# A change to a kernel

A Trainium2 kernel in raw Bass. Each change is traced through the code before it is run; then its result is given, and at the end why.

## The inputs

From the reference program:

~~~python
kernel_name = 'mk_seq_preln_d2_jaxref_r4_c2e89f'
~~~

The reference program's inputs, by name, type and shape:

~~~text
L0_attn_x: float32 [4, 1024, 256]
L0_attn_w_qkv: float32 [768, 256]
L0_attn_w_swiglu: float32 [512, 256]
L0_attn_w_out: float32 [256, 256]
L0_ffn_wqkv: float32 [2, 256, 1536]
L0_ffn_q_scale: float32 [2, 64]
L0_ffn_k_scale: float32 [2, 64]
L0_ffn_wo: float32 [2, 512, 256]
L0_ffn_ln_g: float32 [2, 256]
L0_ffn_ln_b: float32 [2, 256]
L0_ffn_w1: float32 [2, 256, 1364]
L0_ffn_b1: float32 [2, 1364]
L0_ffn_w2: float32 [2, 682, 256]
L0_ffn_b2: float32 [2, 256]
L1_attn_w_qkvw: float32 [256, 1024]
L1_attn_w_out: float32 [256, 256]
L1_ffn_w_gate: float32 [704, 256]
L1_ffn_w_up: float32 [704, 256]
L1_ffn_w_down: float32 [256, 704]
~~~

## The kernel

This version passes the check below. Parts that the changes do not touch are left out, as marked.

~~~python
from contextlib import ExitStack
import numpy as np
import concourse.bass as bass
from concourse import mybir
F32 = mybir.dt.float32
BF16 = mybir.dt.bfloat16
I32 = mybir.dt.int32
ALU = mybir.AluOpType
ACT = mybir.ActivationFunctionType
AX_X = mybir.AxisListType.X
P = 128
B = 4
T = 8
D = 256
KD = D // P
HEADS, DH = 8, 64
INNER = HEADS * DH
HID = 682
HC = 6
LAYERS = 2
# ... lines 21 to 24 left out
GROUPS = 2 * G4
# ... lines 26 to 29 left out
FF = 704
QB = 16
MASKED = -1e30
# ... lines 33 to 38 stand in the diff
        return None
    return t * (B * per) + ((s - lag) * per + done)
def wait(eng, sem, value):
    if value is not None:
        eng.wait_ge(sem, value)
def hold(eng, sem, value, held):
    wait(eng, sem, value)
# ... lines 46 to 69 stand in the diff
            return ctx.enter_context(nc.sbuf_tensor(name, shape, dt))
        def sem(name):
            return ctx.enter_context(nc.semaphore(name))
        bank = [ctx.enter_context(nc.psum_tensor(f"bank{i}", [P, 512], F32)) for i in range(8)]
        X = sb("X", [P, T, B, D])
        F = sb("F", [P, 2, T, B, D])
        F0, F1 = F[:, 0], F[:, 1]
# ... lines 77 to 81 left out
        arena = sb("arena", [P, ARENA])
        def lay(at):
            def take(*shape):
                nonlocal at
                n = int(np.prod(shape))
                v = arena[:, at:at + n]
                at += n
                assert at <= ARENA, at
                if len(shape) == 1:
                    return v
                names = "abcdef"[:len(shape)]
                return v.rearrange(f"p ({' '.join(names)}) -> p {' '.join(names)}",
                                   **{k: m for k, m in zip(names, shape)})
            return take
        take = lay(ARENA - 10366)
# ... lines 97 to 105 left out
        take = lay(0)
# ... lines 107 to 112 left out
        kT, vr = take(B, 4, 2 * P), take(B, 2, INNER)
# ... lines 114 to 118 left out
        on, oT = take(INNER), take(4, P)
        hss, hrn = take(2, 16), take(2, 16)
        nmx, sm, rsm = take(2, 2), take(2, HEADS), take(HEADS)
        take = lay(2 * 3 * INNER + 4 * D + 2 * 2 * HID + HC * D + 4 + 2 * HC + D + 4 * DH + B * D +
                   4 * T * DH + 3 * D // 2 + B * 4 * 2 * P + B * 2 * INNER + 4 * 2 * P)
# ... lines 124 to 129 stand in the diff
        prodD, prodP = take(2, 2, I4, 64), take(2, 2, I4, 64)
        sc4 = take(I4, I4, C4)
        sm4, o4, ow4 = take(8, 2, C4), take(8, 2, 64), take(8, 2, 64)
        mx4 = take(I4, C4)
        oT4 = take(4, 2, 8, 16)
        st4, mv4, rs4 = take(B, 6), take(B, 2), take(B, 2)
# ... lines 136 to 153 stand in the diff
        (s1_ss, s1_re, s1_rr, s1_w, s1_kv, s1_cum, s1_acc_ok, s1_d, s1_y_ok, s1_yps, s1_yT_ok) = (
            sem(f"s1_{x}") for x in ("ss", "re", "rr", "w", "kv", "cum", "acc", "d", "y", "yps", "yT"))
        (s1_ug, s1_tg_ok, s1_t2, s1_sg_ok, s1_sps, s1_sT_ok, s1_out, s1_x, s1_st2, s1_mv2, s1_ve2, s1_rs2, s1_f) = (
            sem(f"s1_{x}") for x in ("ug", "tg", "t2", "sg", "sps", "sT", "out", "x", "st2", "mv2", "ve2", "rs2", "f"))
        lw_in, mw_in, rot_ok = sem("lw_in"), sem("mw_in"), sem("rot_ok")
        s2_in = [sem(f"s2_in{s}") for s in range(B)]
        (s2_hps, s2_hT_ok, s2_q, s2_k, s2_v, s2_sq, s2_vr, s2_rot, s2_ss, s2_mx, s2_rn, s2_add, s2_qk) = (
            sem(f"s2_{x}") for x in ("hps", "hT", "q", "k", "v", "sq", "vr", "rot", "ss", "mx", "rn", "add", "qk"))
        (s2_qps, s2_qT, s2_kps, s2_kT, s2_s, s2_max, s2_p, s2_pps, s2_pT, s2_o, s2_rsm, s2_on, s2_ops, s2_oT,
         s2_y, s2_f) = (sem(f"s2_{x}") for x in ("qps", "qT", "kps", "kT", "s", "max", "p", "pps", "pT", "o",
                                                  "rsm", "on", "ops", "oT", "y", "f"))
        (s3_in, s3_st, s3_mv, s3_ve, s3_rs, s3_hn_ok, s3_hps, s3_hT_ok, s3_ag, s3_gg, s3_hh, s3_y, s3_b2, s3_f) = (
            sem(f"s3_{x}") for x in ("in", "st", "mv", "ve", "rs", "hn", "hps", "hT", "ag", "gg", "hh", "y", "b2", "f"))
        w4_in, w5_in, x_out, held = sem("w4_in"), sem("w5_in"), sem("x_out"), sem("held")
        (s4_x2, s4_st, s4_mv, s4_ve, s4_rs, s4_h, s4_hps, s4_hT, s4_w, s4_wq, s4_qD, s4_qP, s4_s, s4_max,
         s4_sub, s4_e, s4_sum, s4_rcp) = (sem(f"s4_{x}") for x in (
             "x2", "st", "mv", "ve", "rs", "h", "hps", "hT", "w", "wq", "qD", "qP", "s", "max", "sub", "e",
# ... lines 171 to 176 stand in the diff
        (s5_xps, s5_xT, s5_gu, s5_tg, s5_t2, s5_hh, s5_hmx, s5_hsc, s5_hn, s5_hp, s5_hr, s5_hq, s5_hbps, s5_haps,
         s5_hbT, s5_haT, s5_y, s5_x) = (sem(f"s5_{x}") for x in (
             "xps", "xT", "gu", "tg", "t2", "hh", "hmx", "hsc", "hn", "hp", "hr", "hq", "hbps", "haps", "hbT",
# ... lines 180 to 188 left out
        def used4(ring, n, A, V, k):
            def before(at, A, V):
                return [x for x in ring[:at] if (A if x[0] == "q" else V) and (ring.index(x) - k) % 2 == 0]
            mine, step = before(k, A, V), n
            if not mine:
                if isinstance(n, int) and n == 0:
                    return None
                mine, step = before(len(ring), True, not isinstance(n, int) or n > 1), n - 1
            kind, u = mine[-1]
            return (s4_s, 8 * step + (u + 1)) if kind == "q" else (s4_o, 8 * step + (u + 1 - 8))
        def products_qk(eng, ring, prod, ready, n, A, V, u):
# ... lines 200 to 203 left out
            eng.tensor_tensor(prod[:, at], QK[:, I, pos, 0].unsqueeze(2).broadcast_to([P, 2, I4, 64]),
                              QK[:, :, pos, 1].unsqueeze(1).broadcast_to([P, 2, I4, 64]), ALU.mult).then_inc(ready, 1)
        def products_pv(eng, ring, prod, ready, n, A, V, u):
            use = used4(ring, n, A, V, ring.index(("v", u)))
            if use is not None:
                eng.wait_ge(*use)
# ... lines 210 to 218 left out
        def _(sp):
            for dst, src in ((s1_wqkv, io["s1_wqkv"]), (s1_wug, io["s1_wug"]), (s1_wo, io["s1_wo"])):
                sp.dma_start(dst, src).then_inc(w1_in, 16)
            for dst, src in ((ident, io["ident"]), (tri, io["tri"])):
                sp.dma_start(dst[:], src).then_inc(c_in, 16)
            xt = io["x"].rearrange("b (t p) d -> p t b d", p=P)
            sp.dma_start(X[:, 0], xt[:, 0]).then_inc(x_in, 16)
            for t in range(1, T):
                sp.wait_ge(x_in, 16 * t)
                sp.dma_start(X[:, t], xt[:, t]).then_inc(x_in, 16)
            sp.dma_start(maskb, io["mask"]).then_inc(c_rot, 16)
            def attention_weights(l):
                for dst, src in ((wqkv, io["wqkv"][l]), (wo, io["wo"][l]), (qks, io["qks"][l]), (rotA, io["rotA"]),
                                 (rotB, io["rotB"])):
                    sp.dma_start(dst, src).then_inc(lw_in, 16)
            def mlp_weights(l):
                for dst, src in ((w1, "w1"), (w2, "w2"), (lng, "ln"), (b1s, "b1"), (b2s, "b2")):
                    sp.dma_start(dst, io[src][l]).then_inc(mw_in, 16)
            def stage(l, t, s):
                if not (isinstance(t, int) and t == 0):
                    sp.wait_ge(s2_hps, ordinal(t, s, B, done=1) + l * (B * T))
                sp.dma_start(hs[:, s, 0:P], F0[:, t, s, 0:P]).then_inc(s2_in[s], 16)
                sp.dma_start(hs[1:P, s, P:D], F0[0:P - 1, t, s, P:D]).then_inc(s2_in[s], 16)
                prev = io["zero"] if isinstance(t, int) and t == 0 else F0[P - 1:P, t - 1, s, P:D]
                sp.dma_start(hs[0:1, s, P:D], prev).then_inc(s2_in[s], 16)
            def stage3(l, t):
                if not (isinstance(t, int) and t == 0):
                    sp.wait_ge(s3_hn_ok, t + l * T)
                sp.dma_start(hs[:, :, 0:P], F1[:, t, :, 0:P]).then_inc(s3_in, 16)
                sp.dma_start(hs[1:P, :, P:D], F1[0:P - 1, t, :, P:D]).then_inc(s3_in, 16)
                if isinstance(t, int) and t == 0:
                    for s in range(B):
                        sp.dma_start(hs[0:1, s, P:D], io["zero"]).then_inc(s3_in, 16)
                else:
# ... lines 253 to 258 stand in the diff
                else:
                    sp.wait_ge(s3_hn_ok, l * T)
                    sp.wait_ge(s3_f, (l - 1) * T + 2)
                for s in range(B):
# ... lines 263 to 269 stand in the diff
                    for s in range(B):
                        stage(l, t, s)
                sp.wait_ge(s2_hps, (l + 1) * (B * T))
                sp.wait_ge(s2_f, l * (B * T) + B)
                stage3(l, 0)
                sp.wait_ge(s2_f, (l + 1) * (B * T))
                if l + 1 < LAYERS:
                    attention_weights(l + 1)
                else:
# ... lines 279 to 289 stand in the diff
                sp.dma_start(ot[:, t], X[:, t]).then_inc(x_out, 16)
            sp.wait_ge(x_out, 16 * T)
        @block.tensor
        def _(pe):
# ... lines 294 to 296 left out
            def turn(dst, src):
                pe.transpose(dst[:, 0:P], src[:, 0:P], ident[:])
# ... lines 299 to 340 left out
            def s2(l, t, s):
# ... lines 342 to 439 left out
            def turn3(l, t):
                pe.wait_ge(s3_hn_ok, t + (l * T + 1))
                for k in range(KD):
                    for s in range(B):
                        mm = pe.transpose(bank[k][:, s * P:(s + 1) * P], s3_hn[:, s, k * P:(k + 1) * P], ident[:])
                mm.then_inc(s3_hps, 1)
            def s3(l, t, last):
# ... lines 447 to 454 left out
                def down(j):
                    n = min(P, HID - j * P)
                    pe.wait_ge(s3_hh, (t + l * T) * HC + (j + 1))
# ... lines 458 to 466 left out
                for j in range(HC):
                    if j == 0 and not (isinstance(t, int) and t == 0):
                        pe.wait_ge(s3_f, t + (l * T + 1))
                    down(j) if j < HC - 2 else None
                    if j + 2 < HC:
                        hidden(j + 2)
                if not last:
                    turn3(l, t + 1)
                down(HC - 2)
                down(HC - 1)
            pe.wait_ge(s1_f, B * T)
            pe.wait_ge(c_rot, 16)
# ... lines 479 to 485 stand in the diff
                    s3(l, t, False)
                s3(l, T - 1, True)
# ... lines 488 to 494 left out
            def project4(m, v):
                if at_least(8 * m + v, 2):
                    pe.wait_ge(s4_wq, 8 * m + (v - 1))
                pos = m % G4
                q = 0 if isinstance(m, int) and m < G4 else 1
                cols = slice(256 * pos, 256 * pos + 256) if isinstance(m, int) else bass.ds(pos * 256, 256)
# ... lines 501 to 505 left out
                mm.then_inc(s4_w, 1)
            def sums4(n, u):
                src, at, ready = product4(n, u)
# ... lines 509 to 532 left out
            def s4(n, A, C, W):
                if C:
                    turn_o(n - 2)
                if W:
                    project4(n + 1, 0)
                if A:
                    sums4(n, 0)
                if W:
                    project4(n + 1, 1)
                if C:
                    out4(n - 2, 0)
                if A:
                    sums4(n, 1)
                if W:
                    project4(n + 1, 2)
                if C:
                    out4(n - 2, 1)
                for u, ws in ((2, (3, 4)), (3, (5,)), (4, (6,)), (5, (7,)), (6, ()), (7, ())):
                    if A:
                        sums4(n, u)
                    for v in ws if W else ():
                        project4(n + 1, v)
# ... lines 555 to 563 left out
            s4(0, A=True, C=False, W=True)
            s4(1, A=True, C=False, W=True)
            s4(2, A=True, C=True, W=True)
            with pe.Fori(3, GROUPS - 1) as n:
# ... lines 568 to 585 stand in the diff
                c, d = back(t, s, 3)
                if valid(c, d):
                    wait(pe, s5_xT, ordinal(c, d, done=1))
                    wait(pe, s5_hh, ordinal(c, d, 2, done=1))
                    o = 3 * (d % 2)
                    for dst, w, lo, m in ((bank[o][:], wg5, 0, 512), (bank[o + 2][:, 0:FF - 512], wg5, 512, FF - 512),
                                          (bank[o + 1][:], wu5, 0, 512),
                                          (bank[o + 2][:, FF - 512:2 * (FF - 512)], wu5, 512, FF - 512)):
# ... lines 594 to 620 left out
        def _(act):
            def s1(t, s):
                c, d = back(t, s, 5)
                if valid(c, d):
                    wait(act, s1_yps, ordinal(c, d, done=1))
                    act.copy(s1_yT, bank[6][:, 0:D].rearrange("p (k n) -> p k n", k=2)).then_inc(s1_yT_ok, 1)
# ... lines 627 to 651 left out
            def s2(l, t, s):
# ... lines 653 to 665 left out
                if valid(*o):
                    act.wait_ge(s2_ops, ordinal(*o, done=1) + L)
                    act.copy(oT, bank[3][:].rearrange("p (k n) -> p k n", k=4)).then_inc(s2_oT, 1)
                if valid(*n):
                    act.wait_ge(s2_hps, ordinal(*n, done=1) + L)
                    act.copy(s2_hT, bank[3][:, 0:D].rearrange("p (k n) -> p k n", k=2)).then_inc(s2_hT_ok, 1)
# ... lines 672 to 689 left out
                if valid(*n):
                    a, b = n
                    act.wait_ge(s2_v, ordinal(a, b, done=1) + L)
                    act.copy(vr[:, b, a % 2, :], bank[2][:]).then_inc(s2_vr, 1)
# ... lines 694 to 699 left out
            def turn3(l, t):
                act.wait_ge(s3_hps, t + (l * T + 1))
                if isinstance(t, int) and t == 0:
                    act.wait_ge(mw_in, 80 * l + 80)
                for k in range(KD):
                    i = act.activation(s3_hT[:, k], bank[k][:], ACT.Identity, scale=lng[:, 0, k:k + 1],
                                       bias=lng[:, 1, k:k + 1])
                i.then_inc(s3_hT_ok, 1)
            def s3(l, t, last):
                for j in range(HC):
                    n = min(P, HID - j * P)
                    act.wait_ge(s3_ag, (t + l * T) * HC + (j + 1))
                    if j >= 2 or not (isinstance(t, int) and t == 0):
                        act.wait_ge(s3_hh, (t + l * T) * HC + (j - 1))
                    act.activation(gg[0:n, j % 2], bank[3 + 2 * (j % 2)][0:n, :], ACT.Gelu,
                                   bias=b1s[0:n, 1, j:j + 1]).then_inc(s3_gg, 1)
# ... lines 716 to 722 stand in the diff
                s3(l, T - 1, True)
            def turn4(t):
                act.wait_ge(s4_hps, t + 1)
                for s in range(B):
                    i = act.copy(hT4[:, s // 2, :, 2 * t:2 * t + 2, s % 2],
# ... lines 728 to 730 left out
            def keep4(m, v):
                act.wait_ge(s4_w, 8 * m + (v + 1))
                if at_least(m, G4):
                    act.wait_ge(s4_ow, m - (G4 - 1))
                act.copy(QK[:, 2 * v:2 * v + 2, m % G4].rearrange("p i z e -> p i (z e)"),
                         bank[6 + v % 2][:].rearrange("p (i e) -> p i e", i=2)).then_inc(s4_wq, 1)
# ... lines 737 to 740 left out
            def s4(n, A, V, C, W):
                if V:
                    exp4(n - 1, 6)
                    exp4(n - 1, 7)
                if W:
                    keep4(n + 1, 0)
                if C:
                    act.wait_ge(s4_ops, n - 1)
                    for z in range(2):
                        for bb in range(2):
                            i = act.copy(oT4[:, :, bb, 4 * z:4 * z + 4].rearrange("p m i r -> p i r m"),
                                         bank[4 + z][:].rearrange("p (i b r m) -> p b i r m", i=4, b=2, m=4)[:, bb])
                    i.then_inc(s4_oT, 1)
                for u, ws in enumerate(((1,), (2, 3), (4,), (5,), (6,), (7,))):
                    if A:
                        exp4(n, u)
                    for v in ws if W else ():
                        keep4(n + 1, v)
# ... lines 759 to 764 left out
            s4(0, A=True, V=False, C=False, W=True)
            s4(1, A=True, V=True, C=False, W=True)
            s4(2, A=True, V=True, C=True, W=True)
            with act.Fori(3, GROUPS - 1) as n:
# ... lines 769 to 783 stand in the diff
                    wait(act, s5_hbps, ordinal(a, b, done=1))
                    wait(act, s5_y, ordinal(a, b, 1, done=1))
                    act.copy(hT5[:, 4], bank[6][:, D:D + P])
                    act.copy(hT5[0:FF - 5 * P, 5], bank[6][0:FF - 5 * P, D + P:D + 2 * P]).then_inc(s5_hbT, 1)
                    wait(act, s5_haps, ordinal(a, b, done=1))
                    act.copy(hT5[:, 0:4], bank[7][:].rearrange("p (j n) -> p j n", j=4)).then_inc(s5_haT, 1)
                a, b = back(t, s, 2)
                if valid(a, b):
                    wait(act, s5_xps, ordinal(a, b, done=1))
                    act.copy(xT5, bank[6][:, 0:D].rearrange("p (k n) -> p k n", k=2)).then_inc(s5_xT, 1)
                c, d = back(t, s, 3)
                if valid(c, d):
# ... lines 796 to 799 left out
                    act.activation(tg5[:, 512:FF], bank[o + 2][:, 0:FF - 512], ACT.Tanh, scale=0.5).then_inc(s5_tg, 1)
            tiles(act, 6, s5)
        @block.vector
        def _(dve):
            def s1(t, s):
                a, b = back(t, s, 1)
                if valid(a, b):
# ... lines 807 to 809 left out
                    dve.tensor_scalar(s1_hn[:, b % 2], X[:, a, b], mv[:, b % 2, 0:1], rs[:, b % 2, 3:4],
                                      ALU.subtract, ALU.mult).then_inc(s1_hn_ok, 1)
                    dve.tensor_scalar(s1_h[:, b % 2], X[:, a, b], mv[:, b % 2, 0:1], rs[:, b % 2, 1:2],
                                      ALU.subtract, ALU.mult).then_inc(s1_h_ok, 1)
                a, b = back(t, s, 4)
                if valid(a, b):
                    wait(dve, s1_cum, ordinal(a, b, done=1))
                    dve.tensor_scalar(s1_den, bank[4][:, 0:D], 1e-6, None, ALU.add).then_inc(s1_d, 1)
                    wait(dve, s1_d, ordinal(a, b, per=3, done=1))
                    dve.scalar_tensor_tensor(s1_den, s1_e[:, b % 2], 1.0, s1_den, ALU.add, ALU.mult).then_inc(s1_d, 1)
                    wait(dve, s1_d, ordinal(a, b, per=3, done=2))
                    dve.reciprocal(s1_rec, s1_den).then_inc(s1_d, 1)
# ... lines 822 to 860 left out
            def s2(l, t, s):
# ... lines 862 to 874 left out
                if valid(*o):
# ... lines 876 to 880 left out
                    dve.tensor_tensor(on.rearrange("p (h d) -> p h d", h=HEADS),
                                      bank[7][:].rearrange("p (h d) -> p h d", h=HEADS),
                                      rsm.unsqueeze(2).broadcast_to([P, HEADS, DH]), ALU.mult).then_inc(s2_on, 1)
# ... lines 884 to 886 left out
                if valid(*o):
                    a, b = o
                    dve.wait_ge(s2_y, ordinal(a, b, done=1) + L)
                    dve.tensor_tensor(F1[:, a, b], bank[7][:, 0:D], F0[:, a, b], ALU.add).then_inc(s2_f, 1)
# ... lines 891 to 895 left out
                if valid(*n):
# ... lines 897 to 905 left out
                    dve.tensor_reduce(hss[:, b % 2], sq.rearrange("p (h d) -> p h d", d=DH), AX_X,
                                      ALU.add).then_inc(s2_ss, 1)
                if valid(*m):
                    keep_p(2)
                if valid(*n):
                    a, b = n
                    dve.wait_ge(s2_ss, ordinal(a, b, done=1) + L)
                    for j in range(2):
                        src = bank[j][:].rearrange("p (h two d) -> p h two d", two=2, d=DH // 2)
                        dst = qkB[:, j * INNER:(j + 1) * INNER].rearrange("p (h two d) -> p h two d", two=2, d=DH // 2)
# ... lines 916 to 922 left out
            def norm3(l, t):
                dve.wait_ge(s3_in, (t + l * T) * 96 + 96)
                for s in range(B):
                    for k in range(2):
                        i = dve.bn_stats(st3[:, s, 6 * k:6 * k + 6], hs[:, s, k * P:(k + 1) * P])
                i.then_inc(s3_st, 1)
                hold(dve, s3_st, t + (l * T + 1), held)
                for s in range(B):
                    i = dve.bn_aggr(mv3[:, s], st3[:, s])
                i.then_inc(s3_mv, 1)
                dve.wait_ge(s3_rs, t + (l * T + 1))
                if not (isinstance(t, int) and t == 0):
                    dve.wait_ge(s3_hps, t + l * T)
# ... lines 936 to 941 stand in the diff
                    dve.wait_ge(s3_gg, (t + l * T) * HC + (j + 1))
                    if j == 0 and not (isinstance(t, int) and t == 0):
                        dve.wait_ge(s3_y, t + l * T)
                    dve.scalar_tensor_tensor(hh[0:n, j], bank[2 + 2 * (j % 2)][0:n, :], b1s[0:n, 0, j:j + 1],
# ... lines 946 to 951 stand in the diff
                    i = dve.tensor_tensor(F0[:, t, 2 * h:2 * h + 2], bank[6 + h][:].rearrange("p (s d) -> p s d", s=2),
                                          F0[:, t, 2 * h:2 * h + 2], ALU.add)
# ... lines 954 to 960 stand in the diff
                s3(l, T - 1, True)
            dve.wait_ge(s3_f, LAYERS * T + 1)
            for t in range(T):
                dve.tensor_tensor(X[:, t], X[:, t], F0[:, t], ALU.add).then_inc(s4_x2, 1)
            dve.wait_ge(s4_x2, T)
            def norm4(t):
                if valid(t, 0):
                    if at_least(t, 1):
                        hold(dve, s4_mv, t, held)
# ... lines 970 to 972 left out
                if at_least(t, 1):
# ... lines 974 to 976 left out
                    for s in range(B):
                        i = dve.tensor_scalar(h4[:, s], X[:, t - 1, s], mv4[:, s, 0:1], rs4[:, s, 1:2],
                                              ALU.subtract, ALU.mult)
                    i.then_inc(s4_h, 1)
                if valid(t, 0):
                    if at_least(t, 1):
                        dve.wait_ge(s4_h, t)
                    hold(dve, s4_st, t + 1, held)
                    for s in range(B):
                        i = dve.bn_aggr(mv4[:, s], st4[:, s])
                    i.then_inc(s4_mv, 1)
            norm4(0)
            norm4(1)
            with dve.Fori(2, T) as t:
                norm4(t)
            norm4(T)
            def max4(n, u):
                dve.wait_ge(s4_s, 8 * n + (u + 1))
                dve.tensor_reduce(mx4[:, 2 * u:2 * u + 2], bank[u % 2][:].rearrange(
                    "p (i j c) -> p i c j", i=2, j=I4), AX_X, ALU.max).then_inc(s4_max, 1)
            def sub4(n, u, V):
# ... lines 998 to 1001 left out
                dve.tensor_tensor(sc4[:, 2 * u:2 * u + 2], bank[u % 2][:].rearrange("p (i j c) -> p i j c", i=2, j=I4),
                                  mx4[:, 2 * u:2 * u + 2].unsqueeze(2).broadcast_to([P, 2, I4, C4]),
                                  ALU.subtract).then_inc(s4_sub, 1)
            def values4(m, u):
                dve.wait_ge(*value4(m, u)[2])
                src, at, _ = value4(m, u)
                dve.tensor_reduce(o4[:, (2 * u) % 8:(2 * u) % 8 + 2, u // 4], src[:, at].rearrange("p i j e -> p i e j"),
                                  AX_X, ALU.add).then_inc(s4_o, 1)
            def total4(m, z):
                dve.wait_ge(s4_e, 8 * m + (2 * z + 2))
                dve.tensor_reduce(sm4[:, (4 * z) % 8:(4 * z) % 8 + 4, z // 2],
                                  sc4[:, 4 * z:4 * z + 4].rearrange("p i j c -> p i c j"), AX_X,
                                  ALU.add).then_inc(s4_sum, 1)
            def add4(m, half):
                dve.wait_ge(s4_y, 2 * m + (half + 1))
                xs = XG[:, m // G4, :, half, m % G4]
                dve.tensor_tensor(xs, bank[4 + half][:].rearrange("p (b d) -> p b d", b=2), xs, ALU.add).then_inc(s4_x, 1)
            def s4(n, A, V, C):
                if A:
                    dve.wait_ge(s4_wq, 8 * n + 8)
# ... lines 1022 to 1076 left out
                if V:
                    dve.wait_ge(s4_sum, 4 * n)
                    dve.reciprocal(sm4, sm4).then_inc(s4_rcp, 1)
# ... lines 1080 to 1085 left out
                if V:
# ... lines 1087 to 1093 left out
                    if C:
# ... lines 1095 to 1097 left out
            s4(0, A=True, V=False, C=False)
            s4(1, A=True, V=True, C=False)
            s4(2, A=True, V=True, C=True)
            with dve.Fori(3, GROUPS - 1) as n:
# ... lines 1102 to 1131 stand in the diff
                for c in chains:
                    c.on(c.mx, 1, 1)
                    dve.tensor_scalar(c.scale, c.scale, 1.0 / 6.0, 1e-12, ALU.mult, ALU.max).then_inc(c.sc, 1)
                for c in chains:
                    c.on(c.sc, 3, 1)
                    dve.reciprocal(c.inverse, c.scale).then_inc(c.sc, 1)
                for c in chains:
                    c.on(c.sc, 3, 2)
                    dve.tensor_scalar(c.inverse, c.inverse, TIES_DOWN, None, ALU.mult).then_inc(c.sc, 1)
                for c in chains:
                    c.on(c.sc, 3, 3)
                    c.free()
                    dve.tensor_tensor(c.n.rearrange("p (n q) -> p n q", q=QB), c.blocks,
                                      c.inverse.unsqueeze(2).broadcast_to([P, c.nb, QB]), ALU.mult).then_inc(c.nn, 1)
                for c in chains:
                    c.on(c.nn, 1, 1)
                    dve.tensor_scalar(c.pw.bitcast(I32), c.n.bitcast(I32), EXPONENT, None,
                                      ALU.bitwise_and).then_inc(c.p, 1)
                for c in chains:
                    c.on(c.p, 2, 1)
                    dve.tensor_scalar(c.pw, c.pw, 1.0, MAGIC, ALU.max, ALU.mult).then_inc(c.p, 1)
                for c in chains:
                    c.on(c.p, 2, 2)
                    dve.tensor_tensor(c.n, c.n, c.pw, ALU.add).then_inc(c.r, 1)
# ... lines 1156 to 1165 left out
            def s5(t, s):
                chains = []
                a, b = back(t, s, 1)
                if valid(a, b):
                    wait(dve, s5_rs, ordinal(a, b, done=1))
                    dve.tensor_scalar(h5[:, b % 2], X[:, a, b], mv5[:, b % 2, 0:1], rs5[:, b % 2, 1:2],
                                      ALU.subtract, ALU.mult).then_inc(s5_h, 1)
# ... lines 1173 to 1183 left out
                if valid(e, f):
                    wait(dve, s5_y, ordinal(e, f, done=1))
                    dve.tensor_tensor(X[:, e, f], bank[7][:, 0:D], X[:, e, f], ALU.add).then_inc(s5_x, 1)
                if valid(c, d):
# ... lines 1188 to 1191 left out
                    chains.append(Chain(c, d, hh5, hn5, hp5, hs5, his5, FF // QB,
# ... lines 1193 to 1197 left out
                if valid(c, d):
                    wait(dve, s5_hh, ordinal(c, d, done=1))
                if valid(t, s):
# ... lines 1201 to 1207 stand in the diff
            pool.memset(mhalf[:], -0.5).then_inc(c_pool, 1)
            pool.wait_ge(c_pool, 1)
            pool.wait_ge(c_in, 32)
            pool.tensor_copy(identb[:], ident[:]).then_inc(c_pool, 1)
            pool.memset(kT[:, :, :, P:2 * P], 0.0)
            def s1(t, s):
                if valid(t, s):
                    hold(pool, s1_mv_ok, ordinal(t, s, done=1), held)
# ... lines 1216 to 1229 left out
                if valid(a, b):
                    wait(pool, s1_h_ok, ordinal(a, b, done=1))
                    pool.tensor_tensor(X[:, a, b], X[:, a, b], s1_h[:, b % 2], ALU.add).then_inc(s1_xh, 1)
                a, b = back(t, s, 4)
                if valid(a, b):
# ... lines 1235 to 1237 left out
                    else:
                        pool.tensor_tensor(s1_acc[:, b], s1_acc[:, b], s1_wkv[:, b % 2],
                                           ALU.add).then_inc(s1_acc_ok, 1)
                a, b = back(t, s, 2)
                if valid(a, b):
                    hold(pool, s1_ss, ordinal(a, b, done=1), held)
                    pool.tensor_scalar(rr[:, b % 2], ss[:, b % 2], RMS_EPS, None, ALU.add).then_inc(s1_re, 1)
# ... lines 1245 to 1249 left out
                if valid(a, b):
                    hold(pool, s1_mv2, ordinal(a, b, done=1), held)
                    pool.tensor_scalar(rs2[:, b % 2, 0:1], mv2[:, b % 2, 1:2], LN_EPS, None, ALU.add).then_inc(s1_ve2, 1)
# ... lines 1253 to 1259 left out
            def s2(l, t, s):
                L = l * (B * T)
                n = back(t, s, 2)
                if valid(*n):
                    a, b = n
                    pool.wait_ge(s2_rot, ordinal(a, b, done=1) + L)
                    pool.tensor_tensor(qkA[:, b % 2], qkA[:, b % 2], qkB, ALU.add).then_inc(s2_add, 1)
                    hold(pool, s2_ss, ordinal(a, b, done=1) + L, held)
                    pool.tensor_scalar(hrn[:, b % 2], hss[:, b % 2], 1e-24, None, ALU.max).then_inc(s2_mx, 1)
                    pool.wait_ge(s2_mx, ordinal(a, b, done=1) + L)
                    pool.tensor_tensor(hrn[:, b % 2], hrn[:, b % 2], mhalf[:], ALU.pow).then_inc(s2_rn, 1)
                    pool.wait_ge(s2_rn, ordinal(a, b, done=1) + L)
                    pool.wait_ge(s2_add, ordinal(a, b, done=1) + L)
                    qk = qkA[:, b % 2].rearrange("p (h d) -> p h d", d=DH)
                    pool.tensor_tensor(qk, qk,
                                       hrn[:, b % 2].unsqueeze(2).broadcast_to([P, 2 * HEADS, DH]),
                                       ALU.mult).then_inc(s2_qk, 1)
            def norm3(l, t):
                hold(pool, s3_mv, t + (l * T + 1), held)
                pool.tensor_scalar(rs3[:, :, 0], mv3[:, :, 1], LN_EPS, None, ALU.add).then_inc(s3_ve, 1)
                pool.wait_ge(s3_ve, t + (l * T + 1))
                pool.tensor_tensor(rs3[:, :, 1], rs3[:, :, 0], mhalf[:, 0:B], ALU.pow).then_inc(s3_rs, 1)
            def s3(l, t, last):
                pool.tensor_tensor(F0[:, t], F1[:, t], b2s.unsqueeze(1).broadcast_to([P, B, D]),
# ... lines 1284 to 1289 stand in the diff
                                   qks[:, 0].rearrange("p q d -> p (q d)").unsqueeze(1).broadcast_to([P, T, 2 * DH]), ALU.mult)
# ... lines 1291 to 1297 stand in the diff
                with pool.Fori(1, T - 1) as t:
                    s3(l, t, False)
                s3(l, T - 1, True)
            with pool.Fori(0, T) as t:
                hold(pool, s4_mv, t + 1, held)
                pool.tensor_scalar(rs4[:, :, 0], mv4[:, :, 1], LN_EPS, None, ALU.add).then_inc(s4_ve, 1)
                pool.wait_ge(s4_ve, t + 1)
                pool.tensor_tensor(rs4[:, :, 1], rs4[:, :, 0], mhalf[:, 0:B], ALU.pow).then_inc(s4_rs, 1)
            def s4(n, A, V):
                if A:
                    hold(pool, s4_wq, 8 * n + 8, held)
                for kind, u in RING_P:
                    if kind == "q" and A:
                        products_qk(pool, RING_P, prodP, s4_qP, n, A, V, u)
                    if kind == "v" and V:
                        products_pv(pool, RING_P, prodP, s4_vP, n, A, V, u)
# ... lines 1314 to 1320 left out
            def s5(t, s):
                if valid(t, s):
                    hold(pool, s5_mv, ordinal(t, s, done=1), held)
                    pool.tensor_scalar(rs5[:, s % 2, 0:1], mv5[:, s % 2, 1:2], LN_EPS, None, ALU.add).then_inc(s5_ve, 1)
                    wait(pool, s5_ve, ordinal(t, s, done=1))
                    pool.tensor_tensor(rs5[:, s % 2, 1:2], rs5[:, s % 2, 0:1], mhalf[:, 0:1], ALU.pow).then_inc(s5_rs, 1)
                for d, src, pw, dst, sc, nb, r_ev, q_ev, ps_ev in (
# ... lines 1328 to 1330 left out
                    if valid(a, b):
                        wait(pool, r_ev, ordinal(a, b, per=2, done=1))
                        pool.tensor_tensor(src, src, pw, ALU.subtract).then_inc(r_ev, 1)
                        wait(pool, r_ev, ordinal(a, b, per=2, done=2))
                        wait(pool, ps_ev, ordinal(a, b, 2, done=1))
                        pool.tensor_tensor(dst[:, b % 2].rearrange("p (n q) -> p n q", q=QB),
                                           src.rearrange("p (n q) -> p n q", q=QB),
                                           sc[:, b % 2].unsqueeze(2).broadcast_to([P, nb, QB]), ALU.mult).then_inc(q_ev, 1)
            tiles(pool, 6, s5)
_OUTS = [((4, 1024, 256), "float32")]
def chunks(a, n=P):
    rows, cols = a.shape[-2:]
    k = -(-rows // n)
    a = np.pad(a, [(0, 0)] * (a.ndim - 2) + [(0, k * n - rows), (0, 0)])
    return np.swapaxes(a.reshape(*a.shape[:-2], k, n, cols), -3, -2)
# ... lines 1346 to 1359 left out
    own, before = np.where(k <= q, 0.0, MASKED), np.where(k >= q, 0.0, MASKED)
# ... lines 1361 to 1365 left out
def layout(i):
    qk = np.stack([i["L0_ffn_q_scale"], i["L0_ffn_k_scale"]], 1)
    swapped = np.concatenate([qk[..., DH // 2:], qk[..., :DH // 2]], -1)
    b1 = i["L0_ffn_b1"].reshape(LAYERS, 2, HID)
    b1 = np.pad(b1, ((0, 0), (0, 0), (0, HC * P - HID))).reshape(LAYERS, 2, HC, P).transpose(0, 3, 1, 2)
    ln = np.stack([i["L0_ffn_ln_g"], i["L0_ffn_ln_b"]], 1).reshape(LAYERS, 2, KD, P).transpose(0, 3, 1, 2)
    return {
        "x": i["L0_attn_x"],
        "s1_wqkv": chunks(i["L0_attn_w_qkv"].T), "s1_wug": chunks(i["L0_attn_w_swiglu"].T),
        "s1_wo": chunks(i["L0_attn_w_out"].T),
        "wqkv": chunks(i["L0_ffn_wqkv"]), "wo": chunks(i["L0_ffn_wo"]), "w1": chunks(i["L0_ffn_w1"]),
# ... lines 1377 to 1384 stand in the diff
    import concourse.bacc as _bacc
    from concourse.bass_utils import run_bass_kernel_spmd as _run
    nc = _bacc.Bacc("TRN2", target_bir_lowering=False, num_devices=1)
    arrays, io = {}, {}
    given = {k: np.asarray(v) for k, v in inputs.items()}
    for name, a in {**layout(given), **constants()}.items():
        a = np.ascontiguousarray(a)
# ... lines 1392 to 1397 stand in the diff
~~~

## The check

Each version is built for the chip and then run in the instruction-level simulator with its race detector on. The run must end, and the outputs must be finite and agree with the reference within bounds. A version can fail by a data race, a semaphore race, a deadlock, NaN or inf, wrong values, a read of memory that it has not written, or a refusal by the build. The simulator fills memory that was never written with NaN and refuses most reads of bytes that still belong to an earlier tile. The race detector takes semaphore waits and drains, with what follows from them, as order. Queue order serves between TensorE's matmuls and transposes, except in the row-tile case below; on another engine it does not order a compute instruction's write after an earlier compute instruction's read, whatever the distance. It also counts as data races, when nothing orders them, two engines on one PSUM bank and 32-partition quadrant, reads included; two matmuls from different row tiles of one tiling mode into one bank and quadrant; and two Pool instructions in which different Q7 cores both read or both write the same 16 partitions, the cores being counted from each operand's start partition. A wait on an engine's compute instruction covers its earlier compute instructions. Most reads of SBUF or PSUM bytes last written under another tensor's name are refused, padding included.

## Change 1, to the kernel above

~~~diff
--- before.py
+++ after.py
@@ -33,6 +33,9 @@
 MAGIC = 1.5 * 2.0 ** 22
 EXPONENT = 0x7F800000
 TIES_DOWN = 1.0 - 2.0 ** -24
+W5 = 2 * 6 * D + 6 * D
+W5P = W5 // (LAYERS * (T - 2))
+W5B = W5P // QB
 ARENA = 28160
 def ordinal(t, s, lag=0, per=1, done=0):
     if isinstance(t, int) and B * t + s - lag < 0:
@@ -46,24 +49,23 @@
     eng.sem_inc(held, 1)
 def back(t, s, n):
     return t + (s - n) // B, (s - n) % B
-def tiles(eng, depth, slot, ahead=None):
+def tiles(eng, depth, slot, between=(None, None)):
     lead = -(-depth // B)
     for n in range(lead * B):
+        if n == between[0]:
+            between[1]()
         slot(n // B, n % B)
     with eng.Fori(lead, T) as t:
         for s in range(B):
             slot(t, s)
     for n in range(T * B, T * B + depth):
-        if ahead and n == T * B + depth - 1:
-            ahead()
+        if n == between[0]:
+            between[1]()
         slot(n // B, n % B)
 def valid(t, s):
     return not isinstance(t, int) or 0 <= t < T
 def at_least(n, least):
     return not isinstance(n, int) or n >= least
-def WEIGHTS5(wg, wu, wd, raw):
-    return ((wg, raw[:, 0:HC * D], FF, D), (wu, raw[:, HC * D:2 * HC * D], FF, D),
-            (wd, raw[:, 2 * HC * D:2 * HC * D + 2 * FF], D, FF))
 def build(nc, io):
     with ExitStack() as ctx:
         def sb(name, shape, dt=F32):
@@ -124,6 +126,9 @@
         s3_hn, s3_hT = take(B, D), take(2, B * P)
         st3, mv3, rs3 = take(B, 12), take(B, 2), take(B, 2)
         gg, hh = take(2, B * P), take(HC, B * P)
+        pieces = kT.rearrange("p b h k -> p (b h k)")
+        w5_raw, w5_n, w5_p, w5_q = (pieces[:, a * W5P:(a + 1) * W5P] for a in range(4))
+        w5_sc, w5_is = (pieces[:, 4 * W5P + a * W5B:4 * W5P + (a + 1) * W5B] for a in range(2))
         take = lay(0)
         w4, wo4 = take(2, 4 * D), take(4, D)
         hT4 = take(2, KD, I4, 2, R4)
@@ -136,18 +141,17 @@
         h4 = prodD.rearrange("p a b c d -> p (a b c d)").rearrange("p (s d) -> p s d", s=16)[:, 0:B]
         XG = X[:].rearrange("p (q b h) g d -> p q b h g d", q=2, b=2)
         QK = F[:].rearrange("p two t s d -> p (two t s d)").rearrange("p (i g z e) -> p i g z e", i=I4, g=G4, z=4)
-        take = lay(0)
+        take = lay(3072)
         wg5, wu5, wd5 = take(KD, FF), take(KD, FF), take(HC, D)
+        wgu_rows, wd_rows = take(2 * HC * D), arena[:, 0:2 * FF]
         h5, xn5, xp5, xT5 = take(2, D), take(D), take(D), take(KD, P)
         tg5, hh5, hn5, hp5, hq5, hT5 = take(FF), take(FF), take(FF), take(FF), take(2, FF), take(HC, P)
         ab5, is5, as5, hs5, his5, has5 = (take(2, D // QB), take(2, D // QB), take(2, D // QB),
                                          take(2, FF // QB), take(2, FF // QB), take(2, FF // QB))
         xq5 = take(2, D)
         st5, mv5, rs5 = take(2, 6), take(2, 2), take(2, 2)
-        raw = F[:].rearrange("p two t s d -> p (two t s d)")
-        NW = 2 * HC * D + 2 * FF
-        wraw, wn5, wp5 = raw[:, 0:NW], raw[:, NW:2 * NW], raw[:, 2 * NW:3 * NW]
-        wmx, wis = raw[:, 3 * NW:3 * NW + NW // QB], raw[:, 3 * NW + NW // QB:3 * NW + 2 * (NW // QB)]
+        weights5 = ((wg5, wgu_rows[:, 0:HC * D], FF, D), (wu5, wgu_rows[:, HC * D:], FF, D), (wd5, wd_rows, D, FF))
+        banks5 = (bank[2], bank[3], bank[6], bank[7])
         c_in, c_pool, c_rot, x_in, w1_in = sem("c_in"), sem("c_pool"), sem("c_rot"), sem("x_in"), sem("w1_in")
         (s1_st_ok, s1_mv_ok, s1_ve, s1_rs_ok, s1_h_ok, s1_hn_ok, s1_xh, s1_hps, s1_hT_ok, s1_qkv) = (
             sem(f"s1_{x}") for x in ("st", "mv", "ve", "rs", "h", "hn", "xh", "hps", "hT", "qkv"))
@@ -171,6 +175,7 @@
              "sum", "rcp"))
         s4_vD, s4_vP, s4_o, s4_on, s4_ow, s4_ops, s4_oT, s4_y, s4_x = (
             sem(f"s4_{x}") for x in ("vD", "vP", "o", "on", "ow", "ops", "oT", "y", "x"))
+        w5_back, w5_out, s5_ws = sem("w5_back"), sem("w5_out"), sem("s5_ws")
         (s5_w, s5_wps, s5_wT, s5_wq, s5_st, s5_mv, s5_ve, s5_rs, s5_h, s5_xmx, s5_xsc, s5_xn, s5_xp, s5_xr,
          s5_xq) = (sem(f"s5_{x}") for x in (
              "w", "wps", "wT", "wq", "st", "mv", "ve", "rs", "h", "xmx", "xsc", "xn", "xp", "xr", "xq"))
@@ -253,6 +258,7 @@
                     for s in range(B):
                         sp.dma_start(hs[0:1, s, P:D], F1[P - 1:P, t - 1, s, P:D]).then_inc(s3_in, 16)
             attention_weights(0)
+            mlp_weights(0)
             for l in range(LAYERS):
                 if l == 0:
                     sp.wait_ge(s1_f, B)
@@ -263,7 +269,7 @@
                     stage(l, 0, s)
                 if l > 0:
                     sp.wait_ge(s3_f, l * T + 1)
-                mlp_weights(l)
+                    mlp_weights(l)
                 if l == 0:
                     sp.wait_ge(s1_f, B * T)
                 with sp.Fori(1, T) as t:
@@ -279,11 +285,17 @@
                     sp.dma_start(w4, io["w4"]).then_inc(w4_in, 16)
                     for half in range(2):
                         sp.dma_start(wo4[64 * half:64 * half + 64], io["wo4"]).then_inc(w4_in, 16)
-                with sp.Fori(1, T) as t:
-                    stage3(l, t)
-            sp.wait_ge(s4_x, 2 * GROUPS)
-            for n, name, cols in ((0, "wg", HC * D), (HC * D, "wu", HC * D), (2 * HC * D, "wd", 2 * FF)):
-                sp.dma_start(wraw[:, n:n + cols], io[name]).then_inc(w5_in, 16)
+                stage3(l, 1)
+                with sp.Fori(1, T - 1) as t:
+                    n = t + (l * (T - 2) - 1)
+                    sp.dma_start(w5_raw, io["w5"][:, bass.ds(n * W5P, W5P)]).then_inc(w5_in, 16)
+                    stage3(l, t + 1)
+                    hold(sp, s5_wq, n + 1, held)
+                    sp.dma_start(io["w5_quantised"][:, bass.ds(n * W5P, W5P)], w5_q).then_inc(w5_out, 16)
+                    sp.wait_ge(w5_out, 16 * n + 16)
+            sp.wait_ge(s4_w, 8 * GROUPS)
+            sp.dma_start(wgu_rows, io["w5_quantised"][:, 0:2 * HC * D]).then_inc(w5_back, 16)
+            sp.dma_start(wd_rows, io["w5_quantised"][:, 2 * HC * D:2 * HC * D + 2 * FF]).then_inc(w5_back, 16)
             ot = io["out"].rearrange("b (t p) d -> p t b d", p=P)
             for t in range(T):
                 sp.wait_ge(s5_x, B * (t + 1))
@@ -479,7 +491,7 @@
             pe.wait_ge(c_pool, 3)
             with pe.Fori(0, LAYERS) as l:
                 pe.wait_ge(lw_in, 80 * l + 80)
-                tiles(pe, 5, lambda t, s: s2(l, t, s), lambda: turn3(l, 0))
+                tiles(pe, 5, lambda t, s: s2(l, t, s), (B * T + 4, lambda: turn3(l, 0)))
                 pe.wait_ge(mw_in, 80 * l + 80)
                 s3(l, 0, False)
                 with pe.Fori(1, T - 1) as t:
@@ -568,18 +580,19 @@
                 s4(n, A=True, C=True, W=True)
             s4(GROUPS - 1, A=True, C=True, W=False)
             s4(GROUPS, A=False, C=True, W=False)
-            s4(GROUPS + 1, A=False, C=True, W=False)
-            pe.wait_ge(s5_wq, 1)
+            pe.wait_ge(w5_back, 32)
+            pe.wait_ge(s4_wq, 8 * GROUPS)
             n = 0
-            for dst, src, rows, cols in WEIGHTS5(wg5, wu5, wd5, wraw):
+            for dst, src, rows, cols in weights5:
                 for r in range(0, rows, P):
                     for c in range(0, cols, P):
                         h, w = min(P, rows - r), min(P, cols - c)
                         if n >= 4:
                             pe.wait_ge(s5_wT, n - 3)
-                        pe.transpose(bank[n % 4][0:w, 0:h], src[0:h, (r // P) * cols + c:(r // P) * cols + c + w],
+                        pe.transpose(banks5[n % 4][0:w, 0:h], src[0:h, (r // P) * cols + c:(r // P) * cols + c + w],
                                      ident[0:h, 0:h]).then_inc(s5_wps, 1)
                         n += 1
+            s4(GROUPS + 1, A=False, C=True, W=False)
             pe.wait_ge(s5_wT, n)
             def s5(t, s):
                 hc = [min(P, FF - j * P) for j in range(HC)]
@@ -716,7 +729,7 @@
                 if not last:
                     turn3(l, t + 1)
             with act.Fori(0, LAYERS) as l:
-                tiles(act, 5, lambda t, s: s2(l, t, s), lambda: turn3(l, 0))
+                tiles(act, 5, lambda t, s: s2(l, t, s), (B * T + 4, lambda: turn3(l, 0)))
                 s3(l, 0, False)
                 with act.Fori(1, T - 1) as t:
                     s3(l, t, False)
@@ -769,15 +782,15 @@
                 s4(n, A=True, V=True, C=True, W=True)
             s4(GROUPS - 1, A=True, V=True, C=True, W=False)
             s4(GROUPS, A=False, V=True, C=True, W=False)
-            s4(GROUPS + 1, A=False, V=False, C=True, W=False)
             n = 0
-            for dst, src, rows, cols in WEIGHTS5(wg5, wu5, wd5, wraw):
+            for dst, src, rows, cols in weights5:
                 for r in range(0, rows, P):
                     for c in range(0, cols, P):
                         h, w = min(P, rows - r), min(P, cols - c)
                         act.wait_ge(s5_wps, n + 1)
-                        act.copy(dst[0:w, c // P, r:r + h], bank[n % 4][0:w, 0:h]).then_inc(s5_wT, 1)
+                        act.copy(dst[0:w, c // P, r:r + h], banks5[n % 4][0:w, 0:h]).then_inc(s5_wT, 1)
                         n += 1
+            s4(GROUPS + 1, A=False, V=False, C=True, W=False)
             def s5(t, s):
                 a, b = back(t, s, 5)
                 if valid(a, b):
@@ -936,6 +949,34 @@
                 for s in range(B):
                     i = dve.tensor_scalar(s3_hn[:, s], hs[:, s], mv3[:, s, 0:1], rs3[:, s, 1:2], ALU.subtract, ALU.mult)
                 i.then_inc(s3_hn_ok, 1)
+            def weights_a(n):
+                dve.wait_ge(w5_in, 16 * n + 16)
+                dve.tensor_reduce(w5_sc, w5_raw.rearrange("p (n q) -> p n q", q=QB), AX_X, ALU.max,
+                                  apply_absolute_value=True).then_inc(s5_w, 1)
+            def weights_b(n):
+                dve.wait_ge(s5_w, 8 * n + 1)
+                dve.tensor_scalar(w5_sc, w5_sc, 1.0 / 6.0, 1e-12, ALU.mult, ALU.max).then_inc(s5_w, 1)
+            def weights_c(n):
+                dve.wait_ge(s5_w, 8 * n + 2)
+                dve.reciprocal(w5_is, w5_sc).then_inc(s5_w, 1)
+            def weights_d(n):
+                dve.wait_ge(s5_w, 8 * n + 3)
+                dve.tensor_scalar(w5_is, w5_is, TIES_DOWN, None, ALU.mult).then_inc(s5_w, 1)
+            def weights_e(n):
+                dve.wait_ge(s5_w, 8 * n + 4)
+                dve.tensor_tensor(w5_n.rearrange("p (n q) -> p n q", q=QB), w5_raw.rearrange("p (n q) -> p n q", q=QB),
+                                  w5_is.unsqueeze(2).broadcast_to([P, W5B, QB]), ALU.mult).then_inc(s5_w, 1)
+            def weights_f(n):
+                dve.wait_ge(s5_w, 8 * n + 5)
+                dve.tensor_scalar(w5_p.bitcast(I32), w5_n.bitcast(I32), EXPONENT, None, ALU.bitwise_and).then_inc(s5_w, 1)
+            def weights_g(n):
+                dve.wait_ge(s5_w, 8 * n + 6)
+                dve.tensor_scalar(w5_p, w5_p, 1.0, MAGIC, ALU.max, ALU.mult).then_inc(s5_w, 1)
+            def weights_h(n):
+                dve.wait_ge(s5_w, 8 * n + 7)
+                dve.tensor_tensor(w5_n, w5_n, w5_p, ALU.add).then_inc(s5_w, 1)
+            WEIGHTS = ((), (), (weights_a, weights_b), (weights_c, weights_d, weights_e), (weights_f, weights_g),
+                       (weights_h,))
             def s3(l, t, last):
                 for j in range(HC):
                     n = min(P, HID - j * P)
@@ -946,6 +987,9 @@
                                              gg[0:n, j % 2], ALU.add, ALU.mult).then_inc(s3_hh, 1)
                     if j == 1 and not last:
                         norm3(l, t + 1)
+                    if not isinstance(t, int):
+                        for step in WEIGHTS[j]:
+                            step(t + (l * (T - 2) - 1))
                 dve.wait_ge(s3_y, t + (l * T + 1))
                 dve.wait_ge(s3_b2, t + (l * T + 1))
                 for h in range(2):
@@ -954,7 +998,7 @@
                 i.then_inc(s3_f, 1)
             with dve.Fori(0, LAYERS) as l:
                 dve.wait_ge(rot_ok, l + 1)
-                tiles(dve, 5, lambda t, s: s2(l, t, s), lambda: norm3(l, 0))
+                tiles(dve, 5, lambda t, s: s2(l, t, s), (B * T + 4, lambda: norm3(l, 0)))
                 s3(l, 0, False)
                 with dve.Fori(1, T - 1) as t:
                     s3(l, t, False)
@@ -1102,30 +1146,6 @@
                 s4(n, A=True, V=True, C=True)
             s4(GROUPS - 1, A=True, V=True, C=True)
             s4(GROUPS, A=False, V=True, C=True)
-            s4(GROUPS + 1, A=False, V=False, C=True)
-            dve.wait_ge(s4_x, 2 * GROUPS)
-            dve.wait_ge(w5_in, 48)
-            blocks = wraw.rearrange("p (n q) -> p n q", q=QB)
-            dve.tensor_reduce(wmx, blocks, AX_X, ALU.max, apply_absolute_value=True).then_inc(s5_w, 1)
-            dve.wait_ge(s5_w, 1)
-            dve.tensor_scalar(wmx, wmx, 1.0 / 6.0, 1e-12, ALU.mult, ALU.max).then_inc(s5_w, 1)
-            dve.wait_ge(s5_w, 2)
-            dve.reciprocal(wis, wmx).then_inc(s5_w, 1)
-            dve.wait_ge(s5_w, 3)
-            dve.tensor_scalar(wis, wis, TIES_DOWN, None, ALU.mult).then_inc(s5_w, 1)
-            dve.wait_ge(s5_w, 4)
-            each = lambda a: a.unsqueeze(2).broadcast_to([P, NW // QB, QB])
-            dve.tensor_tensor(wn5.rearrange("p (n q) -> p n q", q=QB), blocks, each(wis), ALU.mult).then_inc(s5_w, 1)
-            dve.wait_ge(s5_w, 5)
-            dve.tensor_scalar(wp5.bitcast(I32), wn5.bitcast(I32), EXPONENT, None, ALU.bitwise_and).then_inc(s5_w, 1)
-            dve.wait_ge(s5_w, 6)
-            dve.tensor_scalar(wp5, wp5, 1.0, MAGIC, ALU.max, ALU.mult).then_inc(s5_w, 1)
-            dve.wait_ge(s5_w, 7)
-            dve.tensor_tensor(wn5, wn5, wp5, ALU.add).then_inc(s5_w, 1)
-            dve.wait_ge(s5_w, 8)
-            dve.tensor_tensor(wn5, wn5, wp5, ALU.subtract).then_inc(s5_w, 1)
-            dve.wait_ge(s5_w, 9)
-            dve.tensor_tensor(blocks, wn5.rearrange("p (n q) -> p n q", q=QB), each(wmx), ALU.mult).then_inc(s5_wq, 1)
             def quantise(chains):
                 for c in chains:
                     dve.tensor_reduce(c.scale, c.blocks, AX_X, ALU.max, apply_absolute_value=True).then_inc(c.mx, 1)
@@ -1201,7 +1221,11 @@
                     hold(dve, s5_st, ordinal(t, s, done=1), held)
                     dve.bn_aggr(mv5[:, s % 2], st5[:, s % 2]).then_inc(s5_mv, 1)
                 quantise(chains)
-            tiles(dve, 7, s5)
+            def last4():
+                s4(GROUPS + 1, A=False, V=False, C=True)
+                dve.wait_ge(s4_x, 2 * GROUPS)
+            dve.wait_ge(s4_x, 2 * (GROUPS - 1))
+            tiles(dve, 7, s5, (2, last4))
         @block.gpsimd
         def _(pool):
             pool.memset(ones[:], 1.0)
@@ -1284,6 +1308,13 @@
                                    ALU.add).then_inc(s3_b2, 1)
                 if not last:
                     norm3(l, t + 1)
+                if not isinstance(t, int):
+                    n = t + (l * (T - 2) - 1)
+                    pool.wait_ge(s5_w, 8 * n + 8)
+                    pool.tensor_tensor(w5_n, w5_n, w5_p, ALU.subtract).then_inc(s5_ws, 1)
+                    pool.wait_ge(s5_ws, n + 1)
+                    pool.tensor_tensor(w5_q.rearrange("p (n q) -> p n q", q=QB), w5_n.rearrange("p (n q) -> p n q", q=QB),
+                                       w5_sc.unsqueeze(2).broadcast_to([P, W5B, QB]), ALU.mult).then_inc(s5_wq, 1)
             with pool.Fori(0, LAYERS) as l:
                 pool.wait_ge(lw_in, 80 * l + 80)
                 pool.tensor_tensor(rotA.rearrange("p t q d -> p t (q d)"), rotA.rearrange("p t q d -> p t (q d)"),
@@ -1291,7 +1322,7 @@
                 pool.tensor_tensor(rotB.rearrange("p t q d -> p t (q d)"), rotB.rearrange("p t q d -> p t (q d)"),
                                    qks[:, 1].rearrange("p q d -> p (q d)").unsqueeze(1).broadcast_to([P, T, 2 * DH]),
                                    ALU.mult).then_inc(rot_ok, 1)
-                tiles(pool, 5, lambda t, s: s2(l, t, s), lambda: norm3(l, 0))
+                tiles(pool, 5, lambda t, s: s2(l, t, s), (B * T + 4, lambda: norm3(l, 0)))
                 pool.wait_ge(s2_f, (l + 1) * (B * T))
                 pool.wait_ge(mw_in, 80 * l + 80)
                 s3(l, 0, False)
@@ -1377,8 +1408,9 @@
         "w2": chunks(i["L0_ffn_w2"]), "ln": ln, "b1": b1,
         "b2": np.broadcast_to(i["L0_ffn_b2"][:, None], (LAYERS, P, D)),
         "w4": chunks(i["L1_attn_w_qkvw"]), "wo4": i["L1_attn_w_out"].reshape(4, 64, D).transpose(1, 0, 2),
-        "wg": chunks(i["L1_ffn_w_gate"]).reshape(P, HC * D), "wu": chunks(i["L1_ffn_w_up"]).reshape(P, HC * D),
-        "wd": chunks(i["L1_ffn_w_down"]).reshape(P, 2 * FF),
+        "w5": np.concatenate([chunks(i["L1_ffn_w_gate"]).reshape(P, HC * D), chunks(i["L1_ffn_w_up"]).reshape(P, HC * D),
+                              chunks(i["L1_ffn_w_down"]).reshape(P, 2 * FF), np.zeros((P, W5 - 2 * HC * D - 2 * FF), np.float32)],
+                             1),
         "qks": np.broadcast_to(np.stack([qk, swapped], 1)[:, None], (LAYERS, P, 2, 2, DH)),
     }
 def kernel(**inputs):
@@ -1392,6 +1424,7 @@
         arrays[f"in_{name}"] = a
         io[name] = nc.dram_tensor(f"in_{name}", a.shape, mybir.dt.from_np(a.dtype), kind="ExternalInput").ap()
     io["out"] = nc.dram_tensor("out_0", _OUTS[0][0], F32, kind="ExternalOutput").ap()
+    io["w5_quantised"] = nc.dram_tensor("w5_quantised", (P, W5), F32, kind="Internal").ap()
     build(nc, io)
     r = _run(nc, [arrays], core_ids=[0])
     return r.results[0]["out_0"]
~~~

### Trace

1. The hunks in order.
- Constants: W5 = 4608, W5P = 4608/12 = 384, W5B = 24.
- `tiles` takes a `between` pair; `WEIGHTS5` goes.
- `w5_raw`, `w5_n`, `w5_p`, `w5_q`, `w5_sc`, `w5_is` become views of `kT`.
- The stage-5 layout starts at 3072; `wgu_rows`, `wd_rows` (arena 0:1408) and `banks5` (2, 3, 6, 7) are new, and `raw` on F goes.
- New semaphores: `w5_back`, `w5_out`, `s5_ws`.
- SP: `mlp_weights(0)` moves up; `stage3` is split; piece loads and stores run in the loop; the reload waits on `s4_w`.
- PE and ACT: weight transposes move before `s4(GROUPS + 1)`.
- DVE: `weights_a` to `weights_h` run in `s3`; `last4` runs inside stage 5.
- Pool: two tail operations per piece. Host: `w5`, and DRAM `w5_quantised`.

2. `tiles` with `(B * T + 4, ...)`: the depth is 5, so the last loop covers n = 32..36 and 36 = T*B + depth - 1, the old place. The lead loop covers 0..7 and never meets 36. For DVE stage 5, `(2, last4)` fires once, in the lead loop. Both placements are as meant.

3. `mlp_weights(0)` early: its bytes precede `kT`. The terms of the `lay(...)` sum before `B * 4 * 2 * P` give 3072+1024+2728+1536+4+12+256+256+1024+2048+384 = 12344. The first-phase layout begins at 28160-10366 = 17794. No overlap follows, and `mw_in` still reaches 80 for layer 0.

4. Piece pipeline, layer 0, t = 1, n = 0. SP loads `w5_raw` after it has waited for `s2_f` of all 32 tiles, so the `kT` reads are over. `weights_a` waits `w5_in` 16; each later step waits `s5_w` 8n+1..8n+7; Pool waits 8n+8, then `s5_ws`, and raises `s5_wq`; SP holds on `s5_wq` 1, stores `w5_q` and waits `w5_out` 16. At n = 5 the values are 96, 41..47, 48, 6 and 96. Reuse of every view passes through SP's next load, so pieces do not collide with each other. n = 11 ends with `w5_out` 192, and 12*384 = 4608 columns are written.

5. Can SP's hold starve `stage3`? In trip t, `stage3(l, t + 1)` is issued before `hold(sp, s5_wq, n + 1, held)`, and it needs only `s3_hn_ok` t+1, raised in DVE's previous `s3`. DVE's `norm3(l, t + 1)` at j = 1 precedes the weights at j = 2..5, and Pool's `norm3` precedes its tail. The chain moves forward.

6. `kT` in layer 1: stale piece values now sit where old keys sat. SP's `stage(1, 0, s)` comes after `w5_out` 96, and layer-1 key writes follow from `s2_in`, so order holds there. Everything stale is finite, and MASKED is -1e30; the masking lines themselves are left out.

7. After layer 1 the bytes are taken over by stage 4, so the addresses matter. `keep4` fills `QK[:, 2 * v:2 * v + 2]` for v = 0..7, so I4 = 16. Half a bank is 256 = 4*64, and F has 16384 elements, so G4 = 4 and GROUPS = 8. `turn4` puts a 128-token tile into two I4 rows, so R4 = 64. `w4` and `wo4` take 3072; `hT4` takes 2*2*16*2*64 = 8192, ending at 11264. `prodD` follows directly, 2*2*16*64 = 4096: columns 11264..15360, its second slot 13312..15360.
`w5_q` is 12344 + 3*384 = 13496..13880. It lies inside the second slot of `prodD`.

8. Who orders the last store of `w5_q` before DVE's first product there? The reader is `sp.dma_start(io["w5_quantised"]..., w5_q).then_inc(w5_out, 16)` at n = 11. Its only waiter is `sp.wait_ge(w5_out, 16 * n + 16)`. After that SP issues nothing another engine needs until `w5_back`: its next line is `sp.wait_ge(s4_w, 8 * GROUPS)`. `stage3(1, 7)` was issued before the store.
The DVE side: `s3(l, T - 1)` needs `s3_in` from that earlier stage; then come `s3_f`, `s4_x2`, `norm4`, PE's transposes and projections, and `s4_wq` before `s4(0, ...)`. `w4_in` was also issued before the loop. None of these follows from `w5_out`, a new semaphore that untouched lines cannot wait on.

9. Could Pool close it? Pool's `s5_wq` write of `w5_q` precedes its stage-4 `s4_rs`, which DVE uses, so Pool's write is ordered. But the store only begins on `s5_wq`; its read ends at `w5_out`. Pool's progress says nothing of the DMA's read. The Trainium skill's DMA page gives the full completion semaphore as the ordering a kernel author has. In time the store is likely over, but for this SP store the detector accepts only waits, with what follows from them. The DMA read against the DVE write in `prodD[:, 1]` is unordered.

10. The reload: `s4_w` 64 means all projections are done. It overwrites 7424..10496 (`hT4`) and 0..1408 (`w4`), both read by projections; `wo4` at 2048..3072 is spared. SP has itself waited for all stores to `w5_quantised`. The transposed weights go to 3072..7424, dead `hT4`. This closes.

11. Banks 6 and 7 are covered by PE's `s4_wq` 64; banks 0, 1, 4, 5 are avoided. The visible stage-4 lines show no late use of 2 and 3. PE and ACT both place the weights before `s4(GROUPS + 1)`, so no cycle forms.

12. Early stage-5 slots: group 7 touches X at t = 4..7, s = 3, while slots 0 and 1 touch (0,0) and (0,1). The wait `s4_x` 14 covers groups 0..6. The layout ends at 17660, below `sc4` at 19456, so `ow4` and `oT4` survive. The waits between the last `values4` and `st5` are partly left out.

13. Weighing: the reload and early stage 5 appear sound. The unordered pair in steps 7 to 9 exists on every schedule and is met as stage 4 starts. The forecast is a data race between the last `w5_q` store and DVE's products in `prodD`.

Verdict before the run: it fails with a data race (chance of passing: 10 in 100).

### Result

The version failed with a data race.

~~~text
RaceCondition: Single-core race (core 0)
WRITE(arena) without proper synchronization with prior op READ(arena) that updates w5_out to 192, but this WRITE only waited on w5_out >= 176. The prior op is SDMA packets on HWDGE queue of SP (qSPDynamicHW) engines 0,1,2,3,4,5,6,7,8,9,10,11,12,13,14,15 (#348 on engine 0).
Prior Instruction I-511 :  SP DMACopy out=[dt.float32@w5_quantised_set:R[SP_tmp_453][[4608, 128], [1, 384]], R64[SP_bcreg1_lo:SP_bcreg1_hi]] in=[dt.float32@arena_set+13496:[[28160, 128], [1, 384]], R64[SP_bcreg1_lo:SP_bcreg1_hi]] queue=qSPDynamicHW mode=Copy oob_is_err=True cce_op=AluOpType.bypass single_packet=False ant_dge_precooked=True  update:S[w5_out]+=16
Current Instruction I-7065 : DVE TensorTensor out=[dt.float32@arena_set+13312:[[28160, 128], [1, 2048]]] in=[dt.float32@F_set+4096:[[16384, 128], [1024, 2], [0, 16], [1, 64]], dt.float32@F_set+64:[[16384, 128], [0, 2], [1024, 16], [1, 64]]] op=AluOpType.mult  update:S[s4_qD]++1
~~~

## Trying a fix

Steps 7 to 9 found this fault. I-511 is the `w5_q` store at arena 13496 that brings `w5_out` to 192; I-7065 is DVE's product at 13312, covered only to 176. DVE must wait for 192 ahead of `s4(0, ...)`, which also covers every later `prodD` write.

~~~diff
--- before.py
+++ after.py
@@ -1140,4 +1140,5 @@
                     dve.tensor_tensor(ow4, o4, QK[:, :, (n - 1) % G4, 3].rearrange("p (h a) e -> p a h e", h=2),
                                       ALU.mult).then_inc(s4_ow, 1)
+            dve.wait_ge(w5_out, 16 * LAYERS * (T - 2))
             s4(0, A=True, V=False, C=False)
             s4(1, A=True, V=True, C=False)
~~~

16 * 2 * 6 is 192, the last value of `w5_out`, so the store's read ends before any product of DVE. SP reaches that store without needing stage 4, so no cycle forms, and SP already waits between stores, so the counts stay ordered. The other piece views end through Pool's `s4_rs` or DVE itself. What remains is a hidden second fault, most likely where early stage-5 slots reuse `prodD` and `prodP` through left-out lines. Chance of passing: 77 in 100.

The patched version passed the check.

The run confirms that `dve.wait_ge(w5_out, 16 * LAYERS * (T - 2))` orders the pair, and it shows no second fault; the patched version was not run on a chip. The patch cures the fault and keeps the whole change. It gives up only the freedom of DVE's first stage-4 products to overlap the last store. The forecast's doubt about early stage-5 slots rested partly on left-out lines, and the check finds no fault there.

## Why change 1 failed

Another engine may overwrite a DMA's source once it has the DMA's full completion count, by its own wait or through a chain of waits. Here DVE had neither that count nor any other signal that follows the last store's read. That the full count is the order to rely on is on the Trainium skill's DMA page. Before the change no store read these bytes: `kT` held keys, whose readers had ended by `s2_f`, and the weights were quantised in `F` after `s4_x`. On a chip the order is missing too, and a late store would save wrong weights. Much work lies between, so actual harm is unlikely; no version was run on a chip.

The trace in hindsight. Steps 7 to 9 decided it, and they hold on the count that matters. The last sentence of step 8 is too broad: the load of `stage3(1, 7)` is issued after SP's wait for `w5_out` 176, so DVE does inherit that count, as the message says. The sentence holds for 192.

The result settles the doubt of step 9, whether some other chain closes the pair: it does not. Steps 6, 11 and 12 rested partly on left-out lines (the masking, the use of banks 2 and 3, the waits after the last `values4`). The patched version keeps those lines and passes the check, so the simulator finds no fault there.

To carry over. When a DMA store out of a scratch view is added and a later phase lays another buffer over those bytes, compute both address ranges and follow the last trip's completion count to the engine that overwrites them. A wait on the issuing queue alone orders another engine only if a signal which that engine awaits comes after it.
